# A change to a kernel

A Trainium2 kernel in raw Bass. Each change is traced through the code before it is run; then its result is given, and at the end why.

## The inputs

From the reference program:

~~~python
kernel_name = 'mk_gps_d2_gnn_r64_6ef481'
~~~

The reference program's inputs, by name, type and shape:

~~~text
x: float32 [128, 512]
src: int32 [2048]
dst: int32 [2048]
edge_weight: float32 [2048]
L0_gnn_W_gcn: float32 [2, 512, 512]
L0_gnn_b_gcn: float32 [2, 512]
L0_gnn_W_mlp: float32 [2, 512, 512]
L0_gnn_b_mlp: float32 [2, 512]
L0_mix_Wq: float32 [512, 512]
L0_mix_Wkv: float32 [1024, 512]
L0_ffn_Wg: float32 [512, 8]
L0_ffn_W1: float32 [8, 512, 1024]
L0_ffn_b1: float32 [8, 1024]
L0_ffn_W2: float32 [8, 1024, 512]
L0_ffn_b2: float32 [8, 512]
L1_gnn_W: float32 [512, 512]
L1_gnn_b: float32 [512]
L1_gnn_diffusion_weights: float32 [4]
L1_mix_W_qkv: float32 [512, 1536]
L1_mix_W_out: float32 [512, 512]
L1_mix_b_out: float32 [512]
L1_ffn_gate_w: float32 [512, 16]
L1_ffn_routing_bias: float32 [16]
L1_ffn_w1: float32 [16, 512, 1365]
L1_ffn_w2: float32 [16, 512, 1365]
L1_ffn_w3: float32 [16, 1365, 512]
L1_ffn_sw1: float32 [512, 1365]
L1_ffn_sw2: float32 [512, 1365]
L1_ffn_sw3: float32 [1365, 512]
~~~

## The kernel

This version passes the check below. Parts that the changes do not touch are left out, as marked.

~~~python
import numpy as np
import concourse.bass as bass
from concourse import mybir
ALU = mybir.AluOpType
ACT = mybir.ActivationFunctionType
AX_X = mybir.AxisListType.X
F32 = mybir.dt.float32
F32R = mybir.dt.float32r
I32 = mybir.dt.int32
P = 128
D = 512
KT = D // P
EDGES = 2048
ET = EDGES // P
EQ = 4
HEADS = 8
DH = D // HEADS
PAIRS = HEADS // 2
PW = 2 * (DH + 1)
# ... lines 20 to 22 left out
EG = P // TOP0
GROUPS = E0 // EG
CHUNKS0 = F0 // D
# ... lines 26 to 35 stand in the diff
TINY = 1e-37
def even(n):
    return n + n % 2
def up32(n):
    return -(-n // 32) * 32
def gps_kernel(nc, x, src, dst, edge_weight, gcn_w, gcn_b, mlp_w, mlp_b, wq, wkv, wg0, w1_0, b1_0, w2_0, b2_0,
               gnn_w, gnn_b, diffusion, wqkv, wout, bout, gate_w, gate_b, w1, w2, w3, sw1, sw2, sw3, out):
# ... lines 43 to 51 stand in the diff
    def place(name, shape, dt, at):
        return nc.alloc_sbuf_tensor_at(name, shape, dt, offset=at)
    class Cursor:
        def __init__(self, at):
            self.at = at
        def __call__(self, name, shape, dt=F32):
# ... lines 58 to 66 stand in the diff
    c = Cursor(at_b)
    wq_raw = c("wq_raw", [P, KT, D])
    wkv_raw = c("wkv_raw", [P, 2 * KT, D])
    gcn_w_sb, mlp_w_sb = [], []
# ... lines 71 to 80 stand in the diff
    mlp_b_row = c("mlp_b_row", [1, 2, D])
    c = Cursor(at_c)
    wk_sb = c("wk_sb", [P, KT, D])
    wv_sb = c("wv_sb", [P, KT, D])
    gnn_w_sb = c("gnn_w_sb", [P, KT, D])
    l1_rows = Cursor(c.at)
# ... lines 87 to 103 stand in the diff
    x2 = d("x2", [P, D])
    x3 = x0
    xn = d("xn", [P, D])
    xnT = d("xnT", [P, KT, P])
    xT_hi = d("xT_hi", [P, KT, P], F32R)
    xT_lo = d("xT_lo", [P, KT, P], F32R)
    ident = d("ident", [P, P])
    iota = d("iota", [P, P])
    ones = d("ones", [P, P])
# ... lines 113 to 121 left out
    gate1_w = d("gate1_w", [P, KT, E1])
    gate1_b = d("gate1_b", [1, E1])
# ... lines 124 to 137 left out
    rank0 = d("rank0", [P, EG])
    small = d("small", [P, 8])
    logits1 = d("logits1", [P, E1])
    rank1 = d("rank1", [P, E1])
    weights1 = d("weights1", [P, 1 + E1])
# ... lines 143 to 152 stand in the diff
    v_aug = e("v_aug", [P, HEADS, DH + 1])
    kv_diag = e("kv_diag", [P, PAIRS, PW])
# ... lines 155 to 171 left out
    exT = f("exT", [P, KT, P])
    mid = f("mid", [P, D])
    midT = f("midT", [P, KT, P])
    unit_out = f("unit_out", [P, D])
    assert max(d.at, e.at, f.at) <= nc.sbuf_usable_end, (d.at, e.at)
    ps = nc.alloc_psum_tensor("ps", [P, 8, 512], F32)
    def bank(i):
# ... lines 179 to 184 stand in the diff
        return nc.alloc_semaphore(name)
    ld_x, ld_edges, ld_small, ld_rows = sem("ld_x"), sem("ld_edges"), sem("ld_small"), sem("ld_rows")
# ... lines 187 to 191 left out
    ld_u1 = [[sem(f"ld_u1_{r}{t}") for t in range(KT)] for r in range(2)]
# ... lines 193 to 201 stand in the diff
    var_ready, rstd_ready = sem("var_ready"), sem("rstd_ready")
    deg_ready, dinv_ready = sem("deg_ready"), sem("dinv_ready")
    xn_ready, xnT_ps, xnT_ready = sem("xn_ready"), sem("xnT_ps"), sem("xnT_ready")
# ... lines 205 to 221 left out
    unit_ready, ffn0_ps = sem("unit_ready"), sem("ffn0_ps")
# ... lines 223 to 231 stand in the diff
    def by_tile(w):
        return w.rearrange("(t p) n -> p t n", p=P)
    def row(v):
# ... lines 235 to 240 stand in the diff
        def _(sp):
            for t, v in ((src_i, src), (dst_i, dst), (ew, edge_weight)):
                sp.dma_start(t[:], v.rearrange("(p t) -> p t", t=ET)).then_inc(ld_edges, 16)
            sp.dma_start(x0[:], x).then_inc(ld_x, 16)
            sp.dma_start(wq_raw[:], by_tile(wq)).then_inc(ld_wq, 16)
            for half in range(2):
                sp.dma_start(wkv_raw[:, KT * half:KT * half + KT], by_tile(wkv[D * half:D * half + D])).then_inc(ld_wkv[half], 16)
            for i in range(2):
# ... lines 249 to 257 stand in the diff
            for t in range(KT):
# ... lines 259 to 269 left out
            sp.dma_start(b1_rows[:], b1_0.rearrange("(g j) f -> j g f", j=EG)).then_inc(ld_b, 16)
            sp.dma_start(b2_rows[:], b2_0.rearrange("(g j) h -> j g h", j=EG)).then_inc(ld_b, 16)
# ... lines 272 to 274 left out
            sp.dma_start(gnn_w_sb[:], by_tile(gnn_w)).then_inc(ld_gnn_w, 16)
            def load_qkv(i, dst):
                sp.dma_start(dst[:], by_tile(wqkv[:, D * i:D * i + D])).then_inc(ld_qkv[i], 16)
# ... lines 278 to 286 left out
                        load_w2(g, r, t)
# ... lines 288 to 325 stand in the diff
        @blk.gpsimd
        def _(pool):
            pg = nc.gpsimd
# ... lines 329 to 333 left out
            pg.iota(iota[:], [[1, P]], base=0, channel_multiplier=0, allow_small_or_imprecise_dtypes=True).then_inc(consts, 1)
            pg.memset(neg_half[:], -0.5).then_inc(consts, 1)
# ... lines 336 to 338 left out
            pg.memset(ones[:], 1.0).then_inc(consts, 1)
# ... lines 340 to 343 left out
            pg.affine_select(out=below16[:], in_=below16[:], compare_op=ALU.is_gt, fill=0.0, base=0,
                             pattern=[[1, E1], [-1, E1]], channel_multiplier=0).then_inc(consts, 1)
            then(pg.memset(group_rows[:], 0.0))
            v = group_rows[:].rearrange("p (j t) -> p j t", j=EG)
            pg.affine_select(out=v, in_=v, compare_op=ALU.not_equal, fill=1.0, base=0,
                             pattern=[[-1, EG], [0, TOP0]], channel_multiplier=1).then_inc(consts, 1)
            def rsqrt_var(l):
                pool.wait_ge(var_ready, l + 1)
                pg.tensor_tensor(rstd[:], var_eps[:], neg_half[:], ALU.pow).then_inc(rstd_ready, 1)
            pool.wait_ge(consts, 2)
            rsqrt_var(0)
            pool.wait_ge(deg_ready, 1)
            pg.tensor_tensor(deg[:, 1:2], deg[:, 0:1], neg_half[:], ALU.pow).then_inc(dinv_ready, 1)
            for l in range(1, 4):
                rsqrt_var(l)
        @blk.scalar
        def _(act):
            a = nc.scalar
            act.dma_start(gcn_b_row[:], gcn_b.rearrange("(a l) n -> a l n", a=1)).then_inc(ld_rows, 16)
            act.dma_start(mlp_b_row[:], mlp_b.rearrange("(a l) n -> a l n", a=1)).then_inc(ld_rows, 16)
            act.dma_start(gate0_w[:], by_tile(wg0)).then_inc(ld_small, 16)
            act.dma_start(gate1_w[:], by_tile(gate_w)).then_inc(ld_small, 16)
            act.dma_start(gate1_b[:], row(gate_b)).then_inc(ld_small, 16)
            act.dma_start(diff_w[:], row(diffusion).to_broadcast([P, 4])).then_inc(ld_small, 16)
            def copy_wT(i):
                act.wait_ge(wT_ps, i + 1)
                a.copy(wT_sb[:, i % KT, D * (i // KT):D * (i // KT) + D], bank(2 + i % 2)).then_inc(wT_ready, 1)
            def exp_q(l):
                act.wait_ge(negq_ready, l + 1)
                a.activation(neg_q[:], neg_q[:], ACT.Exp).then_inc(expq_ready, 1)
            def exp_k(l):
                act.wait_ge(negk_ready, l + 1)
                a.activation(neg_k[:], neg_k[:], ACT.Exp).then_inc(expk_ready, 1)
            def copy_v(l):
                act.wait_ge(v_ps, l + 1)
                a.copy(v_aug[:, :, 0:DH], bank(4).rearrange("p (h v) -> p h v", h=HEADS)).then_inc(v_ready, 1)
            def copy_ah(i):
                act.wait_ge(ah_ps, i + 1)
                a.copy(ahT[:], tiles(1)).then_inc(ah_ready, 1)
            def copy_gcn(layer):
                act.wait_ge(gcn_ps, layer + 1)
                a.copy(gcnT[:], tiles(7)).then_inc(gcn_ready, 1)
# ... lines 386 to 395 left out
            a.copy(xnT[:], tiles(0)).then_inc(xnT_ready, 1)
# ... lines 397 to 408 left out
            a.activation(probs0[:], bank(1)[:, 0:E0], ACT.Exp, bias=small[:, 0:1],
                         accum_out=small[:, 1:2]).then_inc(exp0_ready, 1)
            with act.Fori(0, GROUPS) as g:
                act.wait_ge(gather_ps, g + 1)
                a.copy(exT[:], tiles(1)).then_inc(exT_ready, 1)
                for r in range(CHUNKS0):
                    act.wait_ge(w1_used[r], KT * g + KT)
# ... lines 416 to 484 stand in the diff
            n_seq = [0]
# ... lines 486 to 493 left out
            def normalise(l, x_in):
                dve.wait_ge(rstd_ready, l + 1)
                v.tensor_scalar(xn[:], x_in[:], mean_var[:, 0:1], rstd[:], ALU.subtract, ALU.mult).then_inc(xn_ready, 1)
# ... lines 497 to 499 left out
            def copy_xnT(l, i):
                dve.wait_ge(xnT_ps, l + 1)
                v.tensor_copy(xnT[:], tiles(i)).then_inc(xnT_ready, 1)
            def negative(ready, i, neg, done):
                dve.wait_ge(*ready)
                v.tensor_scalar(neg[:], bank(i), 0.0, None, ALU.min).then_inc(done, 1)
# ... lines 506 to 516 left out
            def keep_diagonal(l):
                dve.wait_ge(kv_ps, l + 1)
                kv = ps[:, 5:7, 0:2 * PW].rearrange("p b (i c) -> p b i c", i=2)
                own = kv_diag[:].rearrange("p (b i) c -> p b i c", i=2)
                for half in range(2):
                    rows, cols = slice(DH * half, DH * half + DH), slice(PW // 2 * half, PW // 2 * half + PW // 2)
                    last = v.tensor_copy(own[rows, :, :, cols], kv[rows, :, :, cols])
                last.then_inc(kv_ready, 1)
            def attended(l):
                dve.wait_ge(att_ps, l + 1)
                o = ps[:, 3:5, 0:2 * PW].rearrange("p b (h c) -> p b h c", h=HEADS // 2)
# ... lines 528 to 530 left out
                v.tensor_tensor(mix[:].rearrange("p (b h c) -> p b h c", b=2, c=DH), o[:, :, :, 0:DH],
                                r.unsqueeze(3).to_broadcast([P, 2, HEADS // 2, DH]), ALU.mult).then_inc(mix_ready, 1)
# ... lines 533 to 549 stand in the diff
            fill_attention()
            v.memset(weights1[:, 0:1], 1.0)
# ... lines 552 to 555 left out
            then(v.tensor_tensor(ew_lo[:], ew[:], ew_hi[:].bitcast(F32), ALU.subtract))
            dve.wait_ge(consts, N_CONSTS)
            cols = iota[:].unsqueeze(1).to_broadcast([P, EQ, P])
            for q in range(ET // EQ):
# ... lines 560 to 567 left out
                v.tensor_tensor(hot[:, :, 1], hot[:, :, 2].bitcast(F32), of_edge(ew_lo), ALU.mult).then_inc(hot_ready, 1)
# ... lines 569 to 627 left out
            with dve.Fori(0, GROUPS) as g:
# ... lines 629 to 634 left out
                own = probs0[:, bass.ds(EG * g, EG)]
# ... lines 636 to 640 left out
                v.tensor_tensor(hot_tok[:], iota[:, 0:TOP0].unsqueeze(1).to_broadcast([P, EG, TOP0]),
                                rank0[:].unsqueeze(2).to_broadcast([P, EG, TOP0]), ALU.is_equal).then_inc(tok_ready, 1)
                dve.wait_ge(tok_ready, g + 1)
                v.tensor_tensor(hot_gate[:], hot_tok[:], own.unsqueeze(2).to_broadcast([P, EG, TOP0]),
                                ALU.mult).then_inc(hot_gate_ready, 1)
                dve.wait_ge(gateT_ps, g + 1)
                v.tensor_copy(scatter[:], bank(0)[:, 0:P]).then_inc(scatter_ready, 1)
                for r in range(CHUNKS0):
                    dve.wait_ge(midT_ps, CHUNKS0 * g + r + 1)
                    v.tensor_copy(midT[:], tiles(5)).then_inc(midT_ready, 1)
            dve.wait_ge(ffn0_ps, GROUPS)
            then(v.tensor_copy(x2[:], bank(7)))
            layernorm(2, x2)
            fill_attention()
# ... lines 655 to 662 stand in the diff
            attended(1)
            dve.wait_ge(gnn1_ps, 1)
# ... lines 665 to 706 stand in the diff
                then(v.reduce_max(small[:, 2:3], logits1[:], AX_X))
                v.tensor_scalar(small[:, 0:1], small[:, 2:3], -1.0, None, ALU.mult).then_inc(negmax1_ready, 1)
            def router():
                other = logits1[:].unsqueeze(1).to_broadcast([P, E1, E1])
                own = logits1[:].unsqueeze(2).to_broadcast([P, E1, E1])
                v.tensor_tensor(rank_t[0][:], other, own, ALU.is_gt)
                then(v.tensor_tensor(rank_t[1][:], other, own, ALU.is_equal))
                then(v.tensor_tensor(rank_t[1][:], rank_t[1][:], below16[:], ALU.mult))
                then(v.tensor_tensor(rank_t[0][:], rank_t[0][:], rank_t[1][:], ALU.add))
                then(v.tensor_reduce(rank1[:], rank_t[0][:], AX_X, ALU.add))
                dve.wait_ge(exp1_ready, 1)
                w = weights1[:, 1:1 + E1]
                then(v.scalar_tensor_tensor(w, rank1[:], float(K1), w, ALU.is_lt, ALU.mult))
# ... lines 720 to 735 stand in the diff
            t_ = nc.tensor
            mm = t_.matmul
            def transpose_x(l, i):
                pe.wait_ge(xn_ready, l + 1)
                for k in range(KT):
                    last = t_.transpose(tiles(i)[:, k], xn[:, P * k:P * k + P], ident[:])
# ... lines 742 to 748 left out
            def project_kv(i, done, w, ks=range(KT)):
                for k in ks:
                    last = mm(bank(i), xnT[:, k], w[:, k], start=(k == 0), stop=(k == KT - 1))
                if KT - 1 in ks:
                    last.then_inc(done, 1)
# ... lines 754 to 770 left out
            def transpose_w(i):
# ... lines 772 to 779 left out
                raw, o0 = (wq_raw, 0) if part == 0 else (wkv_raw, KT * (part - 1))
# ... lines 781 to 876 left out
            with pe.Fori(0, GROUPS) as g:
# ... lines 878 to 882 left out
                for k in range(KT):
                    last = mm(tiles(1)[:, k], xn[:, P * k:P * k + P], hot_tok[:].rearrange("p j t -> p (j t)"), start=True, stop=True)
                last.then_inc(gather_ps, 1)
                pe.wait_ge(hot_gate_ready, g + 1)
                t_.transpose(bank(0)[:, 0:P], hot_gate[:].rearrange("p j t -> p (j t)"), ident[:]).then_inc(gateT_ps, 1)
                pe.wait_ge(exT_ready, g + 1)
                for r in range(CHUNKS0):
                    for k in range(KT):
# ... lines 891 to 897 stand in the diff
                    for k in range(KT):
                        last = t_.transpose(tiles(5)[:, k], mid[:, P * k:P * k + P], ident[:])
                    last.then_inc(midT_ps, 1)
                    pe.wait_ge(midT_ready, CHUNKS0 * g + r + 1)
                    for k in range(KT):
# ... lines 903 to 909 stand in the diff
                pe.wait_ge(scatter_ready, g + 1)
                mm(bank(7), scatter[:], unit_out[:], start=False, stop=True, skip_group_check=True).then_inc(ffn0_ps, 1)
# ... lines 912 to 914 left out
            pe.wait_ge(xnT_ready, 3)
# ... lines 916 to 931 left out
            last.then_inc(gnn1_ps, 1)
            pe.wait_ge(mix_ready, 2)
            for k in range(KT):
                last = t_.transpose(tiles(0)[:, k], mix[:, P * k:P * k + P], ident[:])
# ... lines 936 to 938 left out
            for k in range(KT):
# ... lines 940 to 1033 stand in the diff
        "L1_ffn_routing_bias", "L1_ffn_w1", "L1_ffn_w2", "L1_ffn_w3", "L1_ffn_sw1", "L1_ffn_sw2", "L1_ffn_sw3"]
def kernel(**inputs):
# ... lines 1036 to 1039 left out
    for name in _INS:
        a = np.ascontiguousarray(inputs[name])
        arrays[f"in_{name}"] = a
        args.append(nc.dram_tensor(f"in_{name}", a.shape, mybir.dt.from_np(a.dtype), kind="ExternalInput").ap())
    args.append(nc.dram_tensor("out_x", (P, D), F32, kind="ExternalOutput").ap())
# ... lines 1045 to 1047 left out
~~~

## The check

Each version is built for the chip and then run in the instruction-level simulator with its race detector on. The run must end, and the outputs must be finite and agree with the reference within bounds. A version can fail by a data race, a semaphore race, a deadlock, NaN or inf, wrong values, a read of memory that it has not written, or a refusal by the build. The simulator fills memory that was never written with NaN and refuses most reads of bytes that still belong to an earlier tile.

## Change 1, to the kernel above

~~~diff
--- before.py
+++ after.py
@@ -26,10 +26,16 @@
 E1 = 16
 K1 = 4
 F1 = 1365
+NE = E1 + 1
 CHUNK = [(0, 512), (512, 512), (1024, F1 - 1024)]
 NC = len(CHUNK)
-G_ALL = NC * (E1 + 1)
-SPLIT3 = NC - 1
+FT = -(-F1 // P)
+REST = F1 - (FT - 1) * P
+DOWN = [(0, 3), (3, 3), (6, 3), (9, 2)]
+HT_CHUNK = [(0, 4), (4, 4), (8, 3)]
+UNITS = 2 * KT + len(DOWN)
+PAIRS_N = 6
+SLOT = 3 * D
 LN_EPS = 1e-5
 ATT_EPS = 1e-6
 LEAK = 0.01
@@ -43,9 +49,10 @@
     base = up32(nc.sbuf_base)
     size_a = 2 * EG * KT * D * 4
     at_a = base
-    size_raw = 2 * up32(KT * F1 * 4) + (2 * KT + 3) * D * 4
+    size_up = up32(F1 * 4)
+    size_pair = 2 * SLOT * 4
     at_b = at_a + size_a
-    size_b = max(size_a, size_raw)
+    size_b = size_a
     at_c = at_b + size_b
     size_c = 4 * KT * D * 4
     at_d = at_c + size_c
@@ -58,9 +65,9 @@
             t = place(name, shape, dt, self.at)
             self.at += up32(int(np.prod(shape[1:])) * 4)
             return t
-    unit_w1 = [place("unit_w1_a", [P, KT, EG, D], F32, at_a), place("unit_w1_b", [P, KT, EG, D], F32, at_b)]
-    unit_w2 = [place("unit_w2_a", [P, KT, EG, D], F32, at_a + size_a // 2),
-               place("unit_w2_b", [P, KT, EG, D], F32, at_b + size_a // 2)]
+    tile_w1 = [place("tile_w1_a", [P, KT, EG, D], F32, at_a), place("tile_w1_b", [P, KT, EG, D], F32, at_b)]
+    tile_w2 = [place("tile_w2_a", [P, KT, EG, D], F32, at_a + size_a // 2),
+               place("tile_w2_b", [P, KT, EG, D], F32, at_b + size_a // 2)]
     c = Cursor(at_a + size_a // 2)
     hot_src = [c(f"hot_src{i}", [P, EQ, P], F32R) for i in range(2)]
     hot_dst = [c(f"hot_dst{i}", [P, EQ, 3, P], F32R) for i in range(2)]
@@ -71,10 +78,17 @@
     for i in range(2):
         gcn_w_sb.append(c(f"gcn_w_sb{i}", [P, KT, D]))
         mlp_w_sb.append(c(f"mlp_w_sb{i}", [P, KT, D]))
+    c = Cursor(at_a)
+    w1_raw = [c(f"w1_raw{k}", [P, F1]) for k in range(KT)]
+    w2_raw = [c(f"w2_raw{k}", [P, F1]) for k in range(KT)]
+    at_late = c.at
+    wq_sb = c("wq_sb", [P, KT, D])
+    wout_sb = c("wout_sb", [P, KT, D])
     c = Cursor(at_b)
-    w1_raw = c("w1_raw", [P, KT, F1])
-    w2_raw = c("w2_raw", [P, KT, F1])
-    w3_raw = c("w3_raw", [P, 2 * KT + 3, D])
+    w3_raw = [c(f"w3_raw{u}", [P, n, D]) for u, (_, n) in enumerate(DOWN)]
+    pair_at = [c.at + size_pair * i for i in range(3)] + [at_c, at_c + size_pair, at_late]
+    s_hi = [place(f"s_hi{i}", [P, SLOT], F32R, at) for i, at in enumerate(pair_at)]
+    s_lo = [place(f"s_lo{i}", [P, SLOT], F32R, at + SLOT * 4) for i, at in enumerate(pair_at)]
     c = Cursor(at_c)
     wT_sb = c("wT_sb", [P, KT, 3 * D])
     gcn_b_row = c("gcn_b_row", [1, 2, D])
@@ -87,17 +101,6 @@
     b1_rows = c("b1_rows", [EG, GROUPS, F0])
     gnn_b_row = l1_rows("gnn_b_row", [1, D])
     bout_row = l1_rows("bout_row", [1, D])
-    c = Cursor(at_a)
-    s1 = [[c("s1_hi0", [P, KT, D], F32R), c("s1_lo0", [P, KT, D], F32R)]]
-    s2 = [[c("s2_hi0", [P, KT, D], F32R), c("s2_lo0", [P, KT, D], F32R)]]
-    s3 = [[c("s3_hi0", [P, KT, D], F32R), c("s3_lo0", [P, KT, D], F32R)]]
-    w = Cursor(c.at)
-    s3.append([c("s3_hi1", [P, KT, D], F32R), c("s3_lo1", [P, KT, D], F32R)])
-    wq_sb = w("wq_sb", [P, KT, D])
-    wout_sb = w("wout_sb", [P, KT, D])
-    c = Cursor(at_c)
-    s1.append([c("s1_hi1", [P, KT, D], F32R), c("s1_lo1", [P, KT, D], F32R)])
-    s2.append([c("s2_hi1", [P, KT, D], F32R), c("s2_lo1", [P, KT, D], F32R)])
     d = Cursor(at_d)
     x0 = d("x0", [P, D])
     x1 = d("x1", [P, D])
@@ -143,10 +146,10 @@
     recip = d("recip", [P, HEADS])
     rank_t = [d(f"rank_t{i}", [P, E1, E1]) for i in range(2)]
     at_e = d.at
-    h = [d(f"h{i}", [P, D]) for i in range(2)]
-    act_a = [d(f"act_a{i}", [P, D]) for i in range(2)]
-    hT_32 = d("hT_32", [P, 3, P])
-    hT = [[d(f"hT_hi{i}", [P, KT, P], F32R), d(f"hT_lo{i}", [P, KT, P], F32R)] for i in range(2)]
+    h = d("h", [P, FT * P])
+    act_a = d("act_a", [P, F1])
+    hT_hi = d("hT_hi", [P, FT, P], F32R)
+    hT_lo = d("hT_lo", [P, FT, P], F32R)
     e = Cursor(at_e)
     q_phi = e("q_phi", [P, PAIRS, P])
     k_phi = e("k_phi", [P, D])
@@ -179,6 +182,8 @@
         return ps[:, i, :]
     def tiles(i):
         return ps[:, i, :].rearrange("p (t n) -> p t n", t=KT)
+    def row_of(i):
+        return ps[:, i:i + NC, :].rearrange("p b n -> p (b n)")[:, 0:F1]
     def poly_bank(k):
         return bank(6 - k % 2)[:, 3 * P:4 * P]
     def sem(name):
@@ -193,9 +198,8 @@
     ld_u2 = [[sem(f"ld_u2_{r}{t}") for t in range(KT)] for r in range(2)]
     ld_gnn_w, ld_wout, ld_l1_rows = sem("ld_gnn_w"), sem("ld_wout"), sem("ld_l1_rows")
     ld_qkv = [sem(f"ld_{i}1") for i in ("q", "k", "v")]
-    ld_w1 = [sem(f"ld_w1_{i}") for i in range(NC)]
-    ld_w2 = [sem(f"ld_w2_{i}") for i in range(NC)]
-    ld_w3 = [sem(f"ld_w3_{i}") for i in range(NC)]
+    ld_up = [[sem(f"ld_w{w}_{k}") for k in range(KT)] for w in (1, 2)]
+    ld_down = [sem(f"ld_w3_{u}") for u in range(len(DOWN))]
     consts = sem("consts")
     pool_seq = sem("pool_seq")
     seq = sem("seq")
@@ -223,9 +227,9 @@
     gnn1_ps, mixT_ps, mixT_ready, wout_ps = sem("gnn1_ps"), sem("mixT_ps"), sem("mixT_ready"), sem("wout_ps")
     x_hi_ready, x_lo_ready = sem("x_hi_ready"), sem("x_lo_ready")
     gate1_ps, negmax1_ready, exp1_ready, weights_ready = sem("gate1_ps"), sem("negmax1_ready"), sem("exp1_ready"), sem("weights_ready")
-    s1_hi, s1_lo, s2_hi, s2_lo, s3_hi, s3_lo = (sem(n) for n in ("s1_hi", "s1_lo", "s2_hi", "s2_lo", "s3_hi", "s3_lo"))
-    a_done, b_done, act_ready, h_ready = sem("a_done"), sem("b_done"), sem("act_ready"), sem("h_ready")
-    hT_ps, hT_hi_ready, hT_lo_ready, down_done = sem("hT_ps"), sem("hT_hi_ready"), sem("hT_lo_ready"), sem("down_done")
+    hi_ready, lo_ready, used = sem("hi_ready"), sem("lo_ready"), sem("used")
+    act_ready, h_ready = sem("act_ready"), sem("h_ready")
+    hT_ps, hT_hi_ready, hT_lo_ready = sem("hT_ps"), sem("hT_hi_ready"), sem("hT_lo_ready")
     out_ready, out_stored = sem("out_ready"), sem("out_stored")
     N_CONSTS = 7
     RANK_STEPS = 4
@@ -235,6 +239,26 @@
         return v.rearrange("(a n) -> a n", a=1)
     w1_0_v = w1_0.rearrange("e (t p) f -> t p e f", p=P)
     w2_0_v = w2_0.rearrange("e (t p) h -> t p e h", p=P)
+    def unit_w1(e, k):
+        return k if isinstance(e, int) and e == 0 else UNITS * e - KT + k
+    def unit_w2(e, k):
+        if isinstance(e, int) and e in (0, NE - 1):
+            return unit_w1(e, KT + k)
+        return UNITS * e - KT + 2 * KT + k
+    def unit_w3(e, u):
+        if isinstance(e, int) and e >= NE - 2:
+            return UNITS * (NE - 1) - KT + KT * (e - NE + 4) + u
+        return UNITS * e + UNITS + u
+    def pair_of_w1(e, k):
+        return (k if isinstance(e, int) and e == 0 else k - KT) % PAIRS_N
+    def pair_of_w2(e, k):
+        if isinstance(e, int) and e in (0, NE - 1):
+            return pair_of_w1(e, KT + k)
+        return (k + KT) % PAIRS_N
+    def pair_of_w3(e, u):
+        if isinstance(e, int) and e >= NE - 2:
+            return (KT * (e - NE + 3) + u) % PAIRS_N
+        return u % PAIRS_N
     block = nc.Block()
     with block as blk:
         @blk.sync
@@ -249,9 +273,9 @@
                 sp.dma_start(gcn_w_sb[i][:], by_tile(gcn_w[i])).then_inc(ld_gcn[i], 16)
                 sp.dma_start(mlp_w_sb[i][:], by_tile(mlp_w[i])).then_inc(ld_mlp[i], 16)
             def load_w1(g, r, t):
-                sp.dma_start(unit_w1[r][:, t], w1_0_v[t, :, bass.ds(EG * g, EG), D * r:D * r + D]).then_inc(ld_u1[r][t], 16)
+                sp.dma_start(tile_w1[r][:, t], w1_0_v[t, :, bass.ds(EG * g, EG), D * r:D * r + D]).then_inc(ld_u1[r][t], 16)
             def load_w2(g, r, t):
-                sp.dma_start(unit_w2[r][:, t], w2_0_v[KT * r + t, :, bass.ds(EG * g, EG), :]).then_inc(ld_u2[r][t], 16)
+                sp.dma_start(tile_w2[r][:, t], w2_0_v[KT * r + t, :, bass.ds(EG * g, EG), :]).then_inc(ld_u2[r][t], 16)
             for t in range(KT):
                 load_w1(0, 0, t)
             sp.wait_ge(hot_used, ET // EQ)
@@ -288,38 +312,53 @@
             sp.wait_ge(w2_used[0], KT * GROUPS)
             load_qkv(0, wq_sb)
             sp.dma_start(wout_sb[:], by_tile(wout)).then_inc(ld_wout, 16)
+            def load_up(raw, landed, w, k):
+                sp.dma_start(raw[k][:], w[P * k:P * k + P, :]).then_inc(landed[k], 16)
+            def load_down(w, u):
+                t0, n = DOWN[u]
+                full = n - 1 if t0 + n == FT else n
+                sp.dma_start(w3_raw[u][:, 0:full], by_tile(w[P * t0:P * (t0 + full), :])).then_inc(ld_down[u], 16)
+                if full < n:
+                    lo, most = P * (t0 + full), REST // 16 * 16
+                    sp.dma_start(w3_raw[u][0:most, full], w[lo:lo + most, :]).then_inc(ld_down[u], 16)
+                    sp.dma_start(w3_raw[u][most:REST, full], w[lo + most:lo + REST, :]).then_inc(ld_down[u], 16)
+            def one(w, i):
+                return w[bass.ds(i, 1)].rearrange("a r n -> (a r) n")
+            def next_w1(e):
+                for k in range(KT):
+                    sp.wait_ge(lo_ready, unit_w1(e - 1, k) + 1)
+                    load_up(w1_raw, ld_up[0], one(w1, e - 1), k)
+            def next_w2(e):
+                for k in range(KT):
+                    sp.wait_ge(lo_ready, unit_w2(e - 1, k) + 1)
+                    load_up(w2_raw, ld_up[1], one(w2, e - 1), k)
+            def next_w3(e):
+                for u in range(len(DOWN)):
+                    sp.wait_ge(lo_ready, unit_w3(e - 1, u) + 1)
+                    load_down(one(w3, e - 1), u)
+            for k in range(KT):
+                load_up(w1_raw, ld_up[0], sw1, k)
+            for k in range(KT):
+                load_up(w2_raw, ld_up[1], sw2, k)
             sp.wait_ge(w1_used[1], KT * GROUPS)
             sp.dma_start(gnn_b_row[:], row(gnn_b)).then_inc(ld_l1_rows, 16)
             sp.dma_start(bout_row[:], row(bout)).then_inc(ld_l1_rows, 16)
-            def load_up(dst, w, j, s):
-                c0, n = CHUNK[j]
-                sp.dma_start(dst[:, :, c0:c0 + n], by_tile(w)[:, :, c0:c0 + n]).then_inc(s[j], 16)
-            def load_down(w, j):
-                c0, n = CHUNK[j]
-                full, rest = n // P, n % P
-                sp.dma_start(w3_raw[:, c0 // P:c0 // P + full], by_tile(w[c0:c0 + full * P, :])).then_inc(ld_w3[j], 16)
-                if rest:
-                    lo, most = c0 + full * P, rest // 16 * 16
-                    sp.dma_start(w3_raw[0:most, c0 // P + full], w[lo:lo + most, :]).then_inc(ld_w3[j], 16)
-                    sp.dma_start(w3_raw[most:rest, c0 // P + full], w[lo + most:lo + rest, :]).then_inc(ld_w3[j], 16)
             sp.wait_ge(w2_used[1], KT * GROUPS)
-            for j in range(NC):
-                load_up(w1_raw, sw1, j, ld_w1)
-                load_up(w2_raw, sw2, j, ld_w2)
-                load_down(sw3, j)
-            def one(w, i):
-                return w[bass.ds(i, 1)].rearrange("a r n -> (a r) n")
-            with sp.Fori(0, E1) as i:
-                for j in range(NC):
-                    sp.wait_ge(s1_lo, NC * i + j + 1)
-                    load_up(w1_raw, one(w1, i), j, ld_w1)
-                    sp.wait_ge(s2_lo, NC * i + j + 1)
-                    load_up(w2_raw, one(w2, i), j, ld_w2)
-                    if j == NC - 1:
-                        sp.wait_ge(down_done, NC * i + j + 1)
-                    else:
-                        sp.wait_ge(s3_lo, SPLIT3 * i + j + 1)
-                    load_down(one(w3, i), j)
+            for u in range(len(DOWN)):
+                load_down(sw3, u)
+            next_w1(1)
+            next_w2(1)
+            next_w1(2)
+            next_w3(1)
+            next_w2(2)
+            with sp.Fori(3, NE - 1) as e:
+                next_w1(e)
+                next_w3(e - 1)
+                next_w2(e)
+            next_w1(NE - 1)
+            next_w2(NE - 1)
+            next_w3(NE - 2)
+            next_w3(NE - 1)
             sp.wait_ge(out_ready, 1)
             sp.dma_start(out, xn[:]).then_inc(out_stored, 16)
             sp.wait_ge(out_stored, 16)
@@ -416,69 +455,88 @@
                     a.activation(mid[:], bank(3 + r), ACT.Gelu).then_inc(mid_ready, 1)
                 act.wait_ge(w2_used[1], KT * g + KT)
                 a.copy(unit_out[:], bank(2)).then_inc(unit_ready, 1)
-            def up_hi(s, raw, landed, stage, used, done):
-                c0, n = s.cols
-                act.wait_ge(landed[s.j], 16 * (s.expert + 1))
-                if s.n > 1:
-                    act.wait_ge(used, s.g - 1)
-                a.copy(stage[s.par][0][:, :, 0:n], raw[:, :, c0:c0 + n]).then_inc(done, 1)
-            def down_hi(s):
-                if s.whole:
-                    return
-                act.wait_ge(ld_w3[s.j], 16 * (s.expert + 1))
-                if s.n > 1:
-                    act.wait_ge(down_done, s.g - 1)
-                a.copy(s3[s.par][0][:], w3_raw[:, s.t0:s.t0 + KT]).then_inc(s3_hi, 1)
-            def silu(s):
-                act.wait_ge(a_done, s.g + 1)
-                if s.n > 1:
-                    act.wait_ge(h_ready, s.g - 1)
-                n = s.cols[1]
-                a.activation(act_a[s.par][:, 0:n], bank(s.par)[:, 0:n], ACT.Silu).then_inc(act_ready, 1)
-            def hT_hi(s):
-                act.wait_ge(hT_ps, s.g + 1)
-                if s.whole:
-                    a.copy(hT_32[:, 0:s.full], tiles(4 + s.par)[:, 0:s.full])
-                    a.copy(hT_32[0:s.rest, s.full], tiles(4 + s.par)[0:s.rest, s.full]).then_inc(hT_hi_ready, 1)
-                else:
-                    a.copy(hT[s.par][0][:], tiles(4 + s.par)).then_inc(hT_hi_ready, 1)
-            def chunk(n, i=None):
-                s = Step(n, i)
-                if n > 1 and not s.last:
-                    up_hi(s, w1_raw, ld_w1, s1, a_done, s1_hi)
-                if n > 1:
-                    hT_hi(Step(n - 2, i))
-                if n > 1 and not s.last:
-                    up_hi(s, w2_raw, ld_w2, s2, b_done, s2_hi)
-                if n == 1:
-                    act.wait_ge(negmax1_ready, 1)
-                    a.activation(weights1[:, 1:1 + E1], logits1[:], ACT.Exp, bias=small[:, 0:1]).then_inc(exp1_ready, 1)
-                silu(Step(n - 1, i))
-                if n > 1:
-                    down_hi(Step(n - 1, i))
+            def hi_up(g, pair, raw, landed, e):
+                act.wait_ge(landed, 16 * (e + 1))
+                if not (isinstance(g, int) and g < PAIRS_N):
+                    act.wait_ge(used, g - PAIRS_N + 1)
+                a.copy(s_hi[pair][:, 0:F1], raw[:]).then_inc(hi_ready, 1)
+            def hi_w1(e, k):
+                hi_up(unit_w1(e, k), pair_of_w1(e, k), w1_raw[k], ld_up[0][k], e)
+            def hi_w2(e, k):
+                hi_up(unit_w2(e, k), pair_of_w2(e, k), w2_raw[k], ld_up[1][k], e)
+            def hi_w3(e, u):
+                t0, n = DOWN[u]
+                act.wait_ge(ld_down[u], (48 if t0 + n == FT else 16) * (e + 1))
+                act.wait_ge(used, unit_w3(e, u) - PAIRS_N + 1)
+                a.copy(s_hi[pair_of_w3(e, u)][:, 0:n * D], w3_raw[u][:].rearrange("p t n -> p (t n)")).then_inc(hi_ready, 1)
+            def silu(e):
+                act.wait_ge(used, unit_w1(e, KT - 1) + 1)
+                if not (isinstance(e, int) and e == 0):
+                    act.wait_ge(h_ready, e)
+                a.activation(act_a[:], row_of(0), ACT.Silu).then_inc(act_ready, 1)
+            def hT_to_hi(e, c):
+                act.wait_ge(hT_ps, NC * e + c + 1)
+                t0, n = HT_CHUNK[c]
+                a.copy(hT_hi[:, t0:t0 + n], tiles(NC + c)[:, 0:n]).then_inc(hT_hi_ready, 1)
             copy_ah(2)
             act.wait_ge(ffn0_ps, GROUPS)
-            up_hi(Step(0), w1_raw, ld_w1, s1, a_done, s1_hi)
+            hi_w1(0, 0)
             exp_k(1)
-            up_hi(Step(0), w2_raw, ld_w2, s2, b_done, s2_hi)
+            hi_w1(0, 1)
             copy_v(1)
             exp_q(1)
-            down_hi(Step(0))
+            hi_w1(0, 2)
             act.wait_ge(gnn1_ps, 1)
-            up_hi(Step(1), w1_raw, ld_w1, s1, a_done, s1_hi)
-            up_hi(Step(1), w2_raw, ld_w2, s2, b_done, s2_hi)
+            hi_w1(0, 3)
+            hi_w2(0, 0)
+            act.wait_ge(wout_ps, 1)
+            hi_w2(0, 1)
             act.wait_ge(xnT_ps, 4)
             a.copy(xT_hi[:], tiles(4)).then_inc(x_hi_ready, 1)
-            for n in range(1, NC):
-                chunk(n)
-            with act.Fori(0, E1 // 2 - 1) as i:
-                for n in range(NC, 3 * NC):
-                    chunk(n, i)
-            for n in range(NC, 3 * NC):
-                chunk(n, E1 // 2 - 1)
-            hT_hi(Step(G_ALL - 2))
-            silu(Step(G_ALL - 1))
-            hT_hi(Step(G_ALL - 1))
+            hi_w2(0, 2)
+            hi_w2(0, 3)
+            act.wait_ge(negmax1_ready, 1)
+            a.activation(weights1[:, 1:1 + E1], logits1[:], ACT.Exp, bias=small[:, 0:1]).then_inc(exp1_ready, 1)
+            def body(e):
+                for k in range(KT):
+                    hi_w1(e, k)
+                    if k == 1 and isinstance(e, int) and e == 1:
+                        silu(0)
+                hi_w3(e - 1, 0)
+                hi_w3(e - 1, 1)
+                hi_w3(e - 1, 2)
+                hT_to_hi(e - 1, 0)
+                hi_w3(e - 1, 3)
+                hT_to_hi(e - 1, 1)
+                hi_w2(e, 0)
+                hT_to_hi(e - 1, 2)
+                hi_w2(e, 1)
+                silu(e)
+                hi_w2(e, 2)
+                hi_w2(e, 3)
+            body(1)
+            with act.Fori(2, NE - 1) as e:
+                body(e)
+            last = NE - 1
+            for k in range(KT):
+                hi_w1(last, k)
+            hi_w2(last, 0)
+            hi_w2(last, 1)
+            hi_w2(last, 2)
+            hT_to_hi(last - 1, 0)
+            hi_w2(last, 3)
+            hT_to_hi(last - 1, 1)
+            hi_w3(last - 1, 0)
+            hT_to_hi(last - 1, 2)
+            hi_w3(last - 1, 1)
+            silu(last)
+            hi_w3(last - 1, 2)
+            hi_w3(last - 1, 3)
+            for u in range(len(DOWN)):
+                hi_w3(last, u)
+            for c, u in ((0, 1), (1, 2), (2, 3)):
+                act.wait_ge(used, unit_w3(last - 1, u) + 1)
+                hT_to_hi(last, c)
         @blk.vector
         def _(dve):
             v = nc.vector
@@ -533,17 +591,19 @@
             def leaky(layer):
                 dve.wait_ge(leak_ready, layer + 1)
                 v.tensor_tensor(gnn[:], bank(0), leak[:], ALU.max).then_inc(gnn_ready, 1)
-            def up_lo(s, raw, stage, hi_done, done):
-                c0, n = s.cols
-                dve.wait_ge(hi_done, s.g + 1)
-                hi, lo = stage[s.par]
-                v.tensor_tensor(lo[:, :, 0:n], raw[:, :, c0:c0 + n], hi[:, :, 0:n].bitcast(F32), ALU.subtract).then_inc(done, 1)
-            def down_lo(s):
-                if s.whole:
-                    return
-                dve.wait_ge(s3_hi, s.g3 + 1)
-                hi, lo = s3[s.par]
-                v.tensor_tensor(lo[:], w3_raw[:, s.t0:s.t0 + KT], hi[:].bitcast(F32), ALU.subtract).then_inc(s3_lo, 1)
+            def lo_up(g, pair, raw):
+                dve.wait_ge(hi_ready, g + 1)
+                v.tensor_tensor(s_lo[pair][:, 0:F1], raw[:], s_hi[pair][:, 0:F1].bitcast(F32), ALU.subtract).then_inc(lo_ready, 1)
+            def lo_w1(e, k):
+                lo_up(unit_w1(e, k), pair_of_w1(e, k), w1_raw[k])
+            def lo_w2(e, k):
+                lo_up(unit_w2(e, k), pair_of_w2(e, k), w2_raw[k])
+            def lo_w3(e, u):
+                n = DOWN[u][1] * D
+                dve.wait_ge(hi_ready, unit_w3(e, u) + 1)
+                pair = pair_of_w3(e, u)
+                v.tensor_tensor(s_lo[pair][:, 0:n], w3_raw[u][:].rearrange("p t n -> p (t n)"),
+                                s_hi[pair][:, 0:n].bitcast(F32), ALU.subtract).then_inc(lo_ready, 1)
             def fill_attention():
                 v.memset(kv_diag[:], 0.0)
                 v.memset(v_aug[:, :, DH:DH + 1], 1.0)
@@ -655,8 +715,8 @@
             copy_xnT(2, 0)
             negative_k(1)
             phi_k(1)
-            up_lo(Step(0), w1_raw, s1, s1_hi, s1_lo)
-            up_lo(Step(0), w2_raw, s2, s2_hi, s2_lo)
+            lo_w1(0, 0)
+            lo_w1(0, 1)
             negative_q(1)
             phi_q(1)
             keep_diagonal(1)
@@ -665,42 +725,27 @@
             v.scalar_tensor_tensor(x1[:], bank(7), 0.0, x2[:], ALU.max, ALU.add)
             dve.wait_ge(mixT_ps, 1)
             v.tensor_copy(mixT[:], tiles(0)).then_inc(mixT_ready, 1)
-            down_lo(Step(0))
+            lo_w1(0, 2)
+            lo_w1(0, 3)
+            v.memset(h[:, F1:FT * P], 0.0)
             dve.wait_ge(wout_ps, 1)
             then(v.tensor_tensor(x3[:], bank(1), x1[:], ALU.add))
             layernorm(3, x3)
             dve.wait_ge(x_hi_ready, 1)
             v.tensor_tensor(xT_lo[:], tiles(4), xT_hi[:].bitcast(F32), ALU.subtract).then_inc(x_lo_ready, 1)
             copy_xnT(3, 4)
-            def gated(s):
-                dve.wait_ge(act_ready, s.g + 1)
-                dve.wait_ge(b_done, s.g + 1)
-                if s.n > 1:
-                    dve.wait_ge(hT_ps, s.g - 1)
-                n = s.cols[1]
-                v.scalar_tensor_tensor(h[s.par][:, 0:n], act_a[s.par][:, 0:n], weights1[:, bass.ds(s.expert, 1)],
-                                       bank(2 + s.par)[:, 0:n], ALU.mult, ALU.mult).then_inc(h_ready, 1)
-            def hT_lo(s):
-                if s.whole:
-                    return
-                dve.wait_ge(hT_hi_ready, s.g + 1)
-                hi, lo = hT[s.par]
-                v.tensor_tensor(lo[:], tiles(4 + s.par), hi[:].bitcast(F32), ALU.subtract).then_inc(hT_lo_ready, 1)
-            def chunk(n, i=None):
-                s = Step(n, i)
-                if not s.last:
-                    up_lo(s, w1_raw, s1, s1_hi, s1_lo)
-                if n == 1:
-                    router_max()
-                if n == 2:
-                    router()
-                if n > 1:
-                    hT_lo(Step(n - 2, i))
-                if not s.last:
-                    up_lo(s, w2_raw, s2, s2_hi, s2_lo)
-                gated(Step(n - 1, i))
-                if n > 1:
-                    down_lo(Step(n - 1, i))
+            def gated(e):
+                dve.wait_ge(act_ready, e + 1)
+                dve.wait_ge(used, unit_w2(e, KT - 1) + 1)
+                if not (isinstance(e, int) and e == 0):
+                    dve.wait_ge(hT_ps, NC * e)
+                v.scalar_tensor_tensor(h[:, 0:F1], act_a[:], weights1[:, bass.ds(e, 1)], row_of(NC),
+                                       ALU.mult, ALU.mult).then_inc(h_ready, 1)
+            def hT_to_lo(e, c):
+                dve.wait_ge(hT_hi_ready, NC * e + c + 1)
+                t0, n = HT_CHUNK[c]
+                v.tensor_tensor(hT_lo[:, t0:t0 + n], tiles(NC + c)[:, 0:n], hT_hi[:, t0:t0 + n].bitcast(F32),
+                                ALU.subtract).then_inc(hT_lo_ready, 1)
             def router_max():
                 dve.wait_ge(gate1_ps, 1)
                 then(v.tensor_copy(logits1[:], bank(7)[:, 0:E1]))
@@ -720,16 +765,48 @@
                 then(v.tensor_reduce(small[:, 6:7], w, AX_X, ALU.add))
                 then(v.reciprocal(small[:, 7:8], small[:, 6:7]))
                 then(v.tensor_scalar(w, w, small[:, 7:8], None, ALU.mult))
-            for n in range(1, NC):
-                chunk(n)
-            with dve.Fori(0, E1 // 2 - 1) as i:
-                for n in range(NC, 3 * NC):
-                    chunk(n, i)
-            for n in range(NC, 3 * NC):
-                chunk(n, E1 // 2 - 1)
-            hT_lo(Step(G_ALL - 2))
-            gated(Step(G_ALL - 1))
-            dve.wait_ge(down_done, G_ALL)
+            lo_w2(0, 0)
+            lo_w2(0, 1)
+            router_max()
+            lo_w2(0, 2)
+            lo_w2(0, 3)
+            router()
+            def body(e):
+                for k in range(KT):
+                    lo_w1(e, k)
+                gated(e - 1)
+                lo_w3(e - 1, 0)
+                lo_w3(e - 1, 1)
+                hT_to_lo(e - 1, 0)
+                lo_w3(e - 1, 2)
+                hT_to_lo(e - 1, 1)
+                lo_w3(e - 1, 3)
+                hT_to_lo(e - 1, 2)
+                for k in range(KT):
+                    lo_w2(e, k)
+            body(1)
+            with dve.Fori(2, NE - 1) as e:
+                body(e)
+            last = NE - 1
+            for k in range(KT):
+                lo_w1(last, k)
+            gated(last - 1)
+            lo_w2(last, 0)
+            lo_w2(last, 1)
+            hT_to_lo(last - 1, 0)
+            lo_w2(last, 2)
+            hT_to_lo(last - 1, 1)
+            lo_w2(last, 3)
+            hT_to_lo(last - 1, 2)
+            for u in range(len(DOWN)):
+                lo_w3(last - 1, u)
+            lo_w3(last, 0)
+            gated(last)
+            for u in range(1, len(DOWN)):
+                lo_w3(last, u)
+            for c in range(NC):
+                hT_to_lo(last, c)
+            dve.wait_ge(used, unit_w3(last, len(DOWN) - 1) + 1)
             v.tensor_tensor(xn[:], bank(6), x3[:], ALU.add).then_inc(out_ready, 1)
         @blk.tensor
         def _(pe):
@@ -891,7 +968,7 @@
                         pe.wait_ge(ld_u1[r][k], 16 * (g + 1))
                         for j in range(EG):
                             own = slice(TOP0 * j, TOP0 * j + TOP0)
-                            last = mm(bank(3 + r)[own], exT[:, k, own], unit_w1[r][:, k, j], start=False, stop=True,
+                            last = mm(bank(3 + r)[own], exT[:, k, own], tile_w1[r][:, k, j], start=False, stop=True,
                                       skip_group_check=True)
                         last.then_inc(w1_used[r], 1)
                     pe.wait_ge(mid_ready, CHUNKS0 * g + r + 1)
@@ -903,7 +980,7 @@
                         pe.wait_ge(ld_u2[r][k], 16 * (g + 1))
                         for j in range(EG):
                             own = slice(TOP0 * j, TOP0 * j + TOP0)
-                            last = mm(bank(2)[own], midT[:, k, own], unit_w2[r][:, k, j], start=False, stop=True,
+                            last = mm(bank(2)[own], midT[:, k, own], tile_w2[r][:, k, j], start=False, stop=True,
                                       skip_group_check=True)
                         last.then_inc(w2_used[r], 1)
                 pe.wait_ge(unit_ready, g + 1)
@@ -940,94 +1017,89 @@
                 last = mm(bank(1), mixT[:, k], wout_sb[:, k], start=False, stop=(k == KT - 1))
             last.then_inc(wout_ps, 1)
             transpose_x(3, 4)
-            def up(s, stage, i, lo_done, free, done):
-                n = even(s.cols[1])
-                if s.last:
-                    raw, landed = (w1_raw, ld_w1) if stage is s1 else (w2_raw, ld_w2)
-                    c0, n = s.cols
-                    pe.wait_ge(landed[s.j], 16 * (s.expert + 1))
-                    pe.wait_ge(free, s.g - 1)
-                    for k in range(KT):
-                        last = mm(bank(i + s.par)[:, 0:n], xnT[:, k], raw[:, k, c0:c0 + n], start=(k == 0), stop=(k == KT - 1))
-                    last.then_inc(done, 1)
-                    return
-                pe.wait_ge(lo_done, s.g + 1)
-                if s.n > 1:
-                    pe.wait_ge(free, s.g - 1)
-                hi, lo = stage[s.par]
+            def up(g, pair, i, k):
+                pe.wait_ge(lo_ready, g + 1)
+                hi, lo = s_hi[pair], s_lo[pair]
+                for c0, n in CHUNK:
+                    for w in (hi, lo):
+                        mm(bank(i + c0 // D)[:, 0:even(n)], xT_hi[:, k], w[:, c0:c0 + even(n)], start=(k == 0 and w is hi), stop=False)
+                if isinstance(g, int) and g == 0:
+                    pe.wait_ge(x_lo_ready, 1)
+                for c0, n in CHUNK:
+                    last = mm(bank(i + c0 // D)[:, 0:even(n)], xT_lo[:, k], hi[:, c0:c0 + even(n)], start=False, stop=(k == KT - 1))
+                last.then_inc(used, 1)
+            def up_w1(e, k):
+                if k == 0 and not (isinstance(e, int) and e == 0):
+                    pe.wait_ge(act_ready, e)
+                up(unit_w1(e, k), pair_of_w1(e, k), 0, k)
+            def up_w2(e, k):
+                if k == 0 and not (isinstance(e, int) and e == 0):
+                    pe.wait_ge(hT_lo_ready, NC * e)
+                up(unit_w2(e, k), pair_of_w2(e, k), NC, k)
+            def transpose_h(e, c):
+                pe.wait_ge(h_ready, e + 1)
+                t0, n = HT_CHUNK[c]
+                for t in range(n):
+                    last = t_.transpose(tiles(NC + c)[:, t], h[:, P * (t0 + t):P * (t0 + t) + P], ident[:])
+                last.then_inc(hT_ps, 1)
+            def down(e, u):
+                pe.wait_ge(lo_ready, unit_w3(e, u) + 1)
+                pair = pair_of_w3(e, u)
+                t0, n = DOWN[u]
+                for i in range(n):
+                    t = t0 + i
+                    if u == 0 and i == 0 or t % KT == 0:
+                        pe.wait_ge(hT_lo_ready, NC * e + t // KT + 1)
+                    rows = REST if t == FT - 1 else P
+                    for a, w in ((hT_hi, s_hi), (hT_hi, s_lo), (hT_lo, s_hi)):
+                        first = isinstance(e, int) and e == 0 and t == 0 and a is hT_hi and w is s_hi
+                        final = isinstance(e, int) and e == NE - 1 and t == FT - 1 and a is hT_lo
+                        last = mm(bank(6), a[0:rows, t], w[pair][0:rows, D * i:D * i + D], start=first, stop=final)
+                last.then_inc(used, 1)
+            pe.wait_ge(x_hi_ready, 1)
+            for k in range(KT):
+                up_w1(0, k)
+                if k == 1:
+                    pe.wait_ge(xnT_ready, 4)
+                    for j in range(KT):
+                        mm(bank(7)[:, 0:E1], xnT[:, j], gate1_w[:, j], start=(j == 0), stop=False)
+                    mm(bank(7)[:, 0:E1], ones[0:1, :], gate1_b[:], start=False, stop=True).then_inc(gate1_ps, 1)
+            for k in range(KT):
+                up_w2(0, k)
+            def body(e):
+                up_w1(e, 0)
+                up_w1(e, 1)
+                transpose_h(e - 1, 0)
+                up_w1(e, 2)
+                transpose_h(e - 1, 1)
+                up_w1(e, 3)
+                transpose_h(e - 1, 2)
+                for u in range(len(DOWN)):
+                    down(e - 1, u)
                 for k in range(KT):
-                    for xT, w in ((xT_hi, hi), (xT_hi, lo), (xT_lo, hi)):
-                        last = mm(bank(i + s.par)[:, 0:n], xT[:, k], w[:, k, 0:n], start=(k == 0 and w is hi and xT is xT_hi),
-                                  stop=(k == KT - 1 and xT is xT_lo))
-                last.then_inc(done, 1)
-            def transpose_h(s):
-                pe.wait_ge(h_ready, s.g + 1)
-                if s.n > 1:
-                    before = s.before
-                    if before.whole:
-                        pe.wait_ge(hT_hi_ready, before.g + 1)
-                    else:
-                        pe.wait_ge(hT_lo_ready, before.g3 + 1)
-                for k in range(s.tiles):
-                    rows = min(P, s.cols[1] - P * k)
-                    last = t_.transpose(tiles(4 + s.par)[0:rows, k], h[s.par][:, P * k:P * k + rows], ident[:])
-                last.then_inc(hT_ps, 1)
-            def down(s):
-                if s.whole:
-                    pe.wait_ge(hT_hi_ready, s.g + 1)
-                    pe.wait_ge(ld_w3[s.j], 48 * (s.expert + 1))
-                    for k in range(s.tiles):
-                        rows = min(P, s.cols[1] - P * k)
-                        last = mm(bank(6), hT_32[0:rows, k], w3_raw[0:rows, s.t0 + k], start=False,
-                                  stop=(s.last and k == s.tiles - 1))
-                else:
-                    pe.wait_ge(hT_lo_ready, s.g3 + 1)
-                    pe.wait_ge(s3_lo, s.g3 + 1)
-                    (h_hi, h_lo), (w_hi, w_lo) = hT[s.par], s3[s.par]
-                    for k in range(KT):
-                        for a, w in ((h_hi, w_hi), (h_hi, w_lo), (h_lo, w_hi)):
-                            last = mm(bank(6), a[:, k], w[:, k], start=(s.first and k == 0 and a is h_hi and w is w_hi),
-                                      stop=False)
-                last.then_inc(down_done, 1)
-            def chunk(n, i=None):
-                s = Step(n, i)
-                up(s, s1, 0, s1_lo, act_ready, a_done)
-                if n > 0:
-                    transpose_h(Step(n - 1, i))
-                up(s, s2, 2, s2_lo, h_ready, b_done)
-                if n > 0:
-                    down(Step(n - 1, i))
-            pe.wait_ge(x_lo_ready, 1)
-            for n in range(NC):
-                chunk(n)
-                if n == 0:
-                    pe.wait_ge(xnT_ready, 4)
-                    for k in range(KT):
-                        mm(bank(7)[:, 0:E1], xnT[:, k], gate1_w[:, k], start=(k == 0), stop=False)
-                    mm(bank(7)[:, 0:E1], ones[0:1, :], gate1_b[:], start=False, stop=True).then_inc(gate1_ps, 1)
-            with pe.Fori(0, E1 // 2 - 1) as i:
-                for n in range(NC, 3 * NC):
-                    chunk(n, i)
-            for n in range(NC, 3 * NC):
-                chunk(n, E1 // 2 - 1)
-            transpose_h(Step(G_ALL - 1))
-            down(Step(G_ALL - 1))
-class Step:
-    def __init__(self, n, i=None):
-        self.n = n
-        self.g = n if i is None else 2 * NC * i + n
-        self.expert = n // NC if i is None else 2 * i + n // NC
-        self.j = n % NC
-        self.par = n % 2
-        self.cols = CHUNK[self.j]
-        self.full, self.rest = self.cols[1] // P, self.cols[1] % P
-        self.tiles = self.full + (self.rest > 0)
-        self.t0 = self.cols[0] // P
-        self.whole = self.j >= SPLIT3
-        self.g3 = SPLIT3 * self.expert + self.j
-        self.before = Step(n - 2, i) if n > 1 else None
-        self.first = i is None and n == 0
-        self.last = isinstance(self.g, int) and self.g == G_ALL - 1
+                    up_w2(e, k)
+            body(1)
+            with pe.Fori(2, NE - 1) as e:
+                body(e)
+            last_e = NE - 1
+            up_w1(last_e, 0)
+            up_w1(last_e, 1)
+            transpose_h(last_e - 1, 0)
+            up_w1(last_e, 2)
+            transpose_h(last_e - 1, 1)
+            up_w1(last_e, 3)
+            transpose_h(last_e - 1, 2)
+            for k in range(KT):
+                up_w2(last_e, k)
+            down(last_e - 1, 0)
+            down(last_e - 1, 1)
+            transpose_h(last_e, 0)
+            down(last_e - 1, 2)
+            transpose_h(last_e, 1)
+            down(last_e - 1, 3)
+            transpose_h(last_e, 2)
+            for u in range(len(DOWN)):
+                down(last_e, u)
 _INS = ["x", "src", "dst", "edge_weight", "L0_gnn_W_gcn", "L0_gnn_b_gcn", "L0_gnn_W_mlp", "L0_gnn_b_mlp",
         "L0_mix_Wq", "L0_mix_Wkv", "L0_ffn_Wg", "L0_ffn_W1", "L0_ffn_b1", "L0_ffn_W2", "L0_ffn_b2", "L1_gnn_W",
         "L1_gnn_b", "L1_gnn_diffusion_weights", "L1_mix_W_qkv", "L1_mix_W_out", "L1_mix_b_out", "L1_ffn_gate_w",
~~~

### Trace

1. Hunks in order.
- Constants: FT=11, REST=85, DOWN, HT_CHUNK, UNITS=12, PAIRS_N=6, SLOT=1536 replace G_ALL and SPLIT3.
- Regions: size_b becomes size_a; tile_w1/tile_w2 are renames.
- SBUF: w1_raw, w2_raw and wq_sb/wout_sb in region a; w3_raw and pairs 0-2 in b; pairs 3-4 at at_c; pair 5 at at_late. h, act_a, hT_hi, hT_lo become single full-width buffers.
- PSUM view row_of; semaphores ld_up, ld_down, hi_ready, lo_ready, used.
- Unit and pair numbering helpers.
- SP loads, ACT hi copies, DVE lo subtractions and PE up/transpose/down rewritten; banks 0-2 hold a, 3-5 hold b and hT, 6 the sum. Step removed.

2. Numbering. Expert 0: w1 units 0-3, w2 4-7. `UNITS * e - KT + k` gives w1(1)=8-11; w3(0)=12-15; w2(1)=16-19; w1(2)=20. At e=15, w2 is 184-187; w1(16)=188-191, w2(16)=192-195, w3(15)=196-199, w3(16)=200-203. Pairs: w1(1) gives (k-4)%6=2,3,4,5, matching 8%6=2; w3(15) gives 4, matching 196%6; w3(16) gives 8%6=2, matching 200%6. In the loops e-1 reaches at most 14, so the general branch is right there.

3. Do hi, lo and used count in that order? ACT, DVE and PE all go w1(e), w3(e-1), w2(e) in `body`, and w1(16), w2(16), w3(15), w3(16) at the end. Each counter has one engine, so each value names one unit.

4. Pair reuse. `act.wait_ge(used, g - PAIRS_N + 1)` holds unit g until PE finished g-6; PE had waited for `lo_ready`, so DVE is done as well. DVE writes s_lo after hi_ready g+1, which carries the same order.

5. Bytes. EG must be at least 4 for the old region a (48+16 KiB). With 65536: w1_raw and w2_raw take 8*5472=43776, wq_sb and wout_sb end at 60160, pair 5 ends at 56064. In b, w3_raw takes 22528 and pairs 0-2 end at 59392. Pairs 3-4 end at at_c+24576, exactly below gnn_b_row. All fit their regions. The d block grows 22368-17920=4448 less 704 from size_b; the whole cannot be summed because d lines are left out.

6. Early overwrites. Pair 0 is first written after `act.wait_ge(ffn0_ps, GROUPS)`, when tile_w1_b is read out. Pairs 3 and 4 lie over wk_sb, wv_sb and gnn_w_sb: units 3 and 4 follow `act.wait_ge(gnn1_ps, 1)`, as the old s1_hi1 did. Pair 5 lies over wq_sb/wout_sb: hi_w2(0, 1) follows `act.wait_ge(wout_ps, 1)`. w1_raw/w2_raw loads follow `sp.wait_ge(w2_used[0], KT * GROUPS)`; PE issues that after w1_used[0] of the same group, and the Trainium skill on TensorE says matmuls complete in program order.

7. Unwritten reads? PE reads even(341)=342 columns, so column 1365 of each pair, while ACT writes 0:1365. For pair 0 that byte is in tile_w1_b, for 3 and 4 in wk_sb, wv_sb, gnn_w_sb, for 5 in wq_sb and wout_sb, all loaded fully before. The product lands in column 341 of bank 2 or 5, outside row_of's 1365. ACT also copies w3_raw[3] rows 85-127 of the last tile, never loaded: bytes 20480-22528 of tile_w1_b, finite; PE takes `[0:rows]` with rows 85. No NaN there.

8. h tail. `v.memset(h[:, F1:FT * P], 0.0)` covers bytes 5460-5632 from at_e, inside v_aug (4096-6176). v_aug's last reader is the kv matmul, and keep_diagonal(1) waited for kv_ps earlier on DVE. gated writes only 0:F1, so the zeros last.

9. PSUM start. up_w1(0,0) waits x_hi_ready, with x_lo_ready after the hi terms. transpose_x(3,4) waited for xn_ready 4, which follows the DVE read of bank 1. Bank 4 is read by the xT_lo subtraction and copy_xnT; PE waits `xnT_ready, 4` at k==1, before up_w2(0,0) writes bank 4. Bank 7 gate values are separate.

10. PSUM steady state. up_w1(e) waits act_ready e, so silu(e-1) has read banks 0-2. transpose_h(e) waits h_ready e+1, so gated has read 3-5. up_w2(e) waits hT_lo_ready 3e, so both hT readers finished; DVE follows ACT bank by bank through hT_hi_ready. No two engines meet in a bank.

11. Single hT buffers: can ACT overwrite hT_hi under down? In body(e), hT_ps comes from transposes PE issues after down(e-2). At the end transpose_h(16,0) follows down(15,1), tiles 0-5, and chunk 0 is tiles 0-3; chunk 1 (4-7) follows down(15,2), through tile 8; chunk 2 follows down(15,3). ACT waits on used again. Closed. act_a is guarded by `act.wait_ge(h_ready, e)`, h by `dve.wait_ge(hT_ps, NC * e)`.

12. Deadlock, prologue. DVE lo_w1(0,1) needs hi 2, issued on ACT before copy_v and exp_q, so negative_q(1) follows. lo_w1(0,2) and (0,3) need ACT past gnn1_ps, which PE gives before mix is needed; mixT_ready is already sent. hi_w2(0,2) needs used 1: x_hi, x_lo and lo 1 are all earlier. router_max follows lo_w2(0,1); ACT reaches negmax1 after hi 8, enough for lo_w2(0,3), then router.

13. body(1): hi units 8, 9 need used 3, 4; silu(0) used 4; unit 14 needs used 9, up_w1(1,0), which needs act_ready 1 and lo 9, both present. hT_to_hi(0,0) needs gated(0), which needs used 8. Unit 18 needs used 13, down(0,0), whose lo 13 and hT_lo 1, 2 come without later units. body(2) repeats: unit 26 needs used 21, supplied after silu(1).

14. Last part: unit 194 needs used 189; unit 198 needs used 193, up_w2(16,0), hence hT_lo_ready 48, which DVE reaches with hi up to 196. Units 202, 203 need down(15,0), down(15,1). gated(16) needs used 196 and act_ready 17. hT_to_hi(16,0) needs used 198. All supplied.

15. SP. next_w1(2) waits units 8-11, fed by next_w1(1). Loop e=3..15 loads w1(e), w3(e-1), w2(e); next_w2(16) waits 184-187, independent of w3(15). Each raw buffer reloads only after its lo, so landed counts never mix: 16 per load, 48 for w3_raw[3]'s three DMAs.

16. Values. `first` holds for e=0, t=0 only; `final` for e=16, t=10. Expert e loads index e-1 and weights1 column e. hT waits fall at t=0, 4, 8, matching HT_CHUNK. The 1365-wide PSUM reads span three banks; the Trainium skill on advanced details says one instruction may read several banks. Operands are two SBUF inputs, or one PSUM input with SBUF others.

17. Forecast: every traced wait closes. The riskiest access is pair 5 over wq_sb/wout_sb, closed by `act.wait_ge(wout_ps, 1)`. What remains uncertain is the SBUF total, whose unseen part cannot be summed. A pass is expected.

Verdict before the run: it passes the check (chance of passing: 86 in 100).

### Result

The version read memory that it had not written, or went out of bounds.

~~~text
RuntimeError: Attempt to read data for sbuf tensor s_hi0_77 (id: 34) accessed memory that's potentially conflicting with
  - tile_w1_b_50 (line 60, 
~~~

## Trying a fix

Step 7 found this read and wrongly called it harmless: `even(n)` takes column 1365 of `s_hi0`, while ACT writes `0:F1`, so that byte still belongs to `tile_w1_b`. Step 7's rows 85-127 of `w3_raw[3]` are the same slip; both need mending.

~~~diff
--- before.py
+++ after.py
@@ -460,4 +460,6 @@
                 if not (isinstance(g, int) and g < PAIRS_N):
                     act.wait_ge(used, g - PAIRS_N + 1)
+                else:
+                    a.copy(s_hi[pair][:, F1:F1 + 1], raw[:, 0:1])
                 a.copy(s_hi[pair][:, 0:F1], raw[:]).then_inc(hi_ready, 1)
             def hi_w1(e, k):
@@ -469,5 +471,10 @@
                 act.wait_ge(ld_down[u], (48 if t0 + n == FT else 16) * (e + 1))
                 act.wait_ge(used, unit_w3(e, u) - PAIRS_N + 1)
-                a.copy(s_hi[pair_of_w3(e, u)][:, 0:n * D], w3_raw[u][:].rearrange("p t n -> p (t n)")).then_inc(hi_ready, 1)
+                full = n - 1 if t0 + n == FT else n
+                pair = pair_of_w3(e, u)
+                done = a.copy(s_hi[pair][:, 0:full * D], w3_raw[u][:, 0:full].rearrange("p t n -> p (t n)"))
+                if full < n:
+                    done = a.copy(s_hi[pair][0:REST, full * D:n * D], w3_raw[u][0:REST, full])
+                done.then_inc(hi_ready, 1)
             def silu(e):
                 act.wait_ge(used, unit_w1(e, KT - 1) + 1)
@@ -594,4 +601,6 @@
             def lo_up(g, pair, raw):
                 dve.wait_ge(hi_ready, g + 1)
+                if isinstance(g, int) and g < PAIRS_N:
+                    v.tensor_tensor(s_lo[pair][:, F1:F1 + 1], raw[:, 0:1], s_hi[pair][:, F1:F1 + 1].bitcast(F32), ALU.subtract)
                 v.tensor_tensor(s_lo[pair][:, 0:F1], raw[:], s_hi[pair][:, 0:F1].bitcast(F32), ALU.subtract).then_inc(lo_ready, 1)
             def lo_w1(e, k):
@@ -600,9 +609,14 @@
                 lo_up(unit_w2(e, k), pair_of_w2(e, k), w2_raw[k])
             def lo_w3(e, u):
-                n = DOWN[u][1] * D
+                t0, n = DOWN[u]
+                full = n - 1 if t0 + n == FT else n
                 dve.wait_ge(hi_ready, unit_w3(e, u) + 1)
                 pair = pair_of_w3(e, u)
-                v.tensor_tensor(s_lo[pair][:, 0:n], w3_raw[u][:].rearrange("p t n -> p (t n)"),
-                                s_hi[pair][:, 0:n].bitcast(F32), ALU.subtract).then_inc(lo_ready, 1)
+                done = v.tensor_tensor(s_lo[pair][:, 0:full * D], w3_raw[u][:, 0:full].rearrange("p t n -> p (t n)"),
+                                       s_hi[pair][:, 0:full * D].bitcast(F32), ALU.subtract)
+                if full < n:
+                    done = v.tensor_tensor(s_lo[pair][0:REST, full * D:n * D], w3_raw[u][0:REST, full],
+                                           s_hi[pair][0:REST, full * D:n * D].bitcast(F32), ALU.subtract)
+                done.then_inc(lo_ready, 1)
             def fill_attention():
                 v.memset(kv_diag[:], 0.0)
~~~

Units 0 to 5 first fill pairs 0 to 5, so each pair's column 1365 gets a finite value in both halves before PE reads it; the product stays outside `row_of`. The last w3 tile is now read only in its 85 loaded rows, which is all PE takes. Increments stay one per unit, on the last instruction, and no space changes. A second fault hidden behind the first, in ordering or in left-out lines, remains the main risk. Chance of passing: 82 in 100.

The patched version passed the check.

The run confirms both edits together: the pad columns and the shortened read of the last `w3` tile; neither was tested alone, and the version was not run on a chip. The patch removes the refused reads and adds no wait. It adds six pad copies on ACT and six pad subtractions on DVE, and it splits the last `w3` unit of each expert in two on both engines. The pad is first filled from column 0, as its rounded value in `s_hi` and the remainder in `s_lo`; three-tile `w3` units later write over it.

## Why change 1 failed

The deciding rule comes from the check: most reads of bytes still belonging to an earlier tile are refused, and this matmul's read was. The column sits at 22528 + 5460 = 27988 bytes into region b. DVE's reads of that buffer stop at the columns that ACT wrote, so PE's read in `up_w1(0, 0)` is the only one that fits.

In the old kernel the 341-wide chunk reused a staging buffer that a 512-wide chunk had filled, and the ragged `w3` tile went to PE directly with `0:rows`. The unloaded rows fall under the same rule, but no run reached them unmended.

By the code only the checker objects: the extra product lands in column 341 of bank 2 or 5, which `row_of` excludes, and PE never uses the extra rows.

The trace in hindsight. Step 7 closed with "all loaded fully before" and "No NaN there", assuming that finite bytes left by another tile may be read. The stated check refuses most such reads whatever the value, so the printed text spoke against this one. The same step let the unloaded rows of `w3_raw[3]` pass on the same ground; the patched version no longer reads them.

Its list of places is also short: pairs 1 and 2 are missing, and the pad of `s_lo0`, at 28672 + 5460 = 34132, lies in `tile_w2_b` if region a is 65536 bytes. Step 17 named the wrong riskiest access.

Two waits are misattributed, without effect on the run. Step 12 says that `lo_w1(0, 2)` needs ACT past `gnn1_ps`, but ACT issues `hi_w1(0, 2)` before that wait. Step 13 gives `down(0, 0)` a wait for hT_lo 2 that, in expert 0, only `down(0, 1)` has.

To carry over. When a buffer is moved over older tiles, check that every column and row that a reader takes is written under the new name, rounded-up columns and the rows past a ragged load included. Under this checker, finite leftovers and an unused product do not excuse the read.
